# A change to a kernel

A Trainium2 kernel in raw Bass. Each change is traced through the code before it is run; then its result is given, and at the end why.

## The inputs

From the reference program:

~~~python
kernel_name = 'mk_hybrid_d2_jaxref_r8_ea5b22'
~~~

The reference program's inputs, by name, type and shape:

~~~text
L0_attn_a_hidden_states: float32 [2, 1024, 128]
L0_attn_a_attention_mask: float32 [4, 128]
L0_attn_a_rel_embeddings: float32 [64, 128]
L0_attn_a_Wq: float32 [128, 128]
L0_attn_a_bq: float32 [128]
L0_attn_a_Wk: float32 [128, 128]
L0_attn_a_bk: float32 [128]
L0_attn_a_Wv: float32 [128, 128]
L0_attn_a_bv: float32 [128]
L0_attn_a_Wo: float32 [128, 128]
L0_attn_a_bo: float32 [128]
L0_attn_a_ln_scale: float32 [128]
L0_attn_a_ln_bias: float32 [128]
L0_attn_b_Wz: float32 [128, 128]
L0_attn_b_bz: float32 [128]
L0_attn_b_Wx: float32 [128, 128]
L0_attn_b_bx: float32 [128]
L0_attn_b_WB: float32 [128, 16]
L0_attn_b_bB: float32 [16]
L0_attn_b_WC: float32 [128, 16]
L0_attn_b_bC: float32 [16]
L0_attn_b_Wdt: float32 [128, 128]
L0_attn_b_bdt: float32 [128]
L0_attn_b_A_log: float32 [128, 16]
L0_attn_b_Wout: float32 [128, 128]
L0_attn_b_bout: float32 [128]
L0_ffn_wqkv: float32 [2, 128, 1536]
L0_ffn_q_scale: float32 [2, 64]
L0_ffn_k_scale: float32 [2, 64]
L0_ffn_wo: float32 [2, 512, 128]
L0_ffn_ln_g: float32 [2, 128]
L0_ffn_ln_b: float32 [2, 128]
L0_ffn_w1: float32 [2, 128, 682]
L0_ffn_b1: float32 [2, 682]
L0_ffn_w2: float32 [2, 341, 128]
L0_ffn_b2: float32 [2, 128]
L1_attn_a_Wq: float32 [128, 256]
L1_attn_a_Wk: float32 [128, 256]
L1_attn_a_Wv: float32 [128, 256]
L1_attn_a_Wo: float32 [256, 128]
L1_attn_a_lambda_q1: float32 [16, 8]
L1_attn_a_lambda_k1: float32 [16, 8]
L1_attn_a_lambda_q2: float32 [16, 8]
L1_attn_a_lambda_k2: float32 [16, 8]
L1_attn_a_rms_scale: float32 [16]
L1_attn_b_w_qkv: float32 [6, 128, 384]
L1_attn_b_w_out: float32 [6, 128, 128]
L1_attn_b_b_out: float32 [6, 128]
L1_attn_b_gamma: float32 [6, 128]
L1_attn_b_beta: float32 [6, 128]
L1_ffn_w_gate: int32 [384, 128]
L1_ffn_w_up: int32 [384, 128]
L1_ffn_w_down: int32 [128, 384]
~~~

## The kernel

This version passes the check below. Parts that the changes do not touch are left out, as marked.

~~~python
import math
from contextlib import ExitStack, contextmanager
import numpy as np
import concourse.bass as bass
from concourse import mybir
F32 = mybir.dt.float32
BF16 = mybir.dt.bfloat16
I32 = mybir.dt.int32
ALU = mybir.AluOpType
ACT = mybir.ActivationFunctionType
AX = mybir.AxisListType
P = 128
D = 128
TOK = 2048
NT = TOK // P
NCH = TOK // 512
class Stage:
    def __init__(self, nc, tag):
        self.nc, self.tag, self.stack, self.sems = nc, tag, ExitStack(), []
    def sb(self, name, shape, dt=F32):
        return self.stack.enter_context(self.nc.sbuf_tensor(f"{self.tag}_{name}", shape, dt))
    def ps(self, name, shape, dt=F32):
        return self.stack.enter_context(self.nc.psum_tensor(f"{self.tag}_{name}", shape, dt))
    def sem(self, name):
        s = self.nc.alloc_semaphore(name=f"{self.tag}_{name}")
        self.sems.append(s)
        return s
# ... lines 28 to 31 left out
    st = Stage(nc, tag)
# ... lines 33 to 36 left out
def layer_norm(nc, st, x, out, eps, tag=""):
# ... lines 38 to 72 left out
def transpose_all(nc, st, x, xT, ident, pt, tag=""):
    turned = st.sem("turned" + tag)
    kept = st.sem("kept" + tag)
# ... lines 76 to 89 left out
HEADS = 16
HD = D // HEADS
SEQ = 1024
BATCH = TOK // SEQ
QT = SEQ // P
# ... lines 95 to 127 left out
def attn_a(nc, x, d, cst):
    G = BATCH * HEADS
# ... lines 130 to 134 left out
        ident = cst["ident"]
# ... lines 136 to 144 left out
    ident = cst["ident"]
# ... lines 146 to 148 left out
        banks = st.ps("banks", [P, 8, 512])
# ... lines 150 to 170 left out
        loaded = st.sem("loaded")
        filled = st.sem("filled")
# ... lines 173 to 177 left out
        table_mm, table_ready = st.sem("table_mm"), st.sem("table_ready")
# ... lines 179 to 343 left out
def since(eng, sem, value):
    if not isinstance(value, int) or value > 0:
        eng.wait_ge(sem, value)
def attn_a_heads(nc, cst, ctx, vh, qh, kh, tab, win):
    ident = cst["ident"]
    G = BATCH * HEADS
    NSTEP = 2 * QT
    PAIRS = QT // 2
    with stage(nc, "ah") as st:
# ... lines 353 to 360 left out
        probT = st.sb("probT", [P, 2, QT, P])
# ... lines 362 to 366 left out
        rinv = st.sb("rinv", [P, 2, QT])
        masks = st.sb("masks", [P, 2, P])
        scores = st.ps("scores", [P, 2, 2, 512])
        turned = st.ps("turned", [P, QT, P])
# ... lines 371 to 383 left out
        pv_done, out_kept, gathered = st.sem("pv_done"), st.sem("out_kept"), st.sem("gathered")
# ... lines 385 to 390 left out
        with nc.Block() as block:
# ... lines 392 to 420 left out
            def _(pe):
# ... lines 422 to 429 left out
                def base(s):
                    par, t = s // QT, s % QT
                    lo = t * P
# ... lines 433 to 453 left out
                def turn(n, s):
                    pe.wait_ge(probs_ready, n + 1)
                    since(pe, kept_a, n)
                    since(pe, kept_v, n)
                    for kt in range(QT):
                        mm = pe.transpose(turned[:, kt, :], prob[:, s % 2, kt * P:(kt + 1) * P], ident[:])
                    mm.then_inc(probs_turned, 1)
                def times_v(n, s, g):
                    if s % QT == 0:
                        pe.wait_ge(v_placed, g + 1)
                    pe.wait_ge(kept_a, n + 1)
                    pe.wait_ge(kept_v, n + 1)
                    since(pe, out_kept, n)
                    for kt in range(QT):
                        r = kt % 4 * 32
                        mm = pe.matmul(outp[r:r + VCOLS, :], v_s[:, s // QT, kt, :], probT[:, s % 2, kt, :],
                                       start=kt < 4, stop=kt >= 4, tile_position=(0, r), skip_group_check=True)
                    mm.then_inc(pv_done, 1)
# ... lines 472 to 516 left out
            def _(dve):
# ... lines 518 to 540 left out
                def run(i, first, last):
                    for s in range(NSTEP):
# ... lines 543 to 545 left out
                        lo, hi = max(t * P - 64, 0), min(t * P + 192, SEQ)
# ... lines 547 to 596 left out
def attn_a_finish(nc, x, d, cst, xn, ctx):
    ident = cst["ident"]
    with stage(nc, "af") as st:
        wo = st.sb("wo", [D, D])
# ... lines 601 to 604 left out
        banks = st.ps("banks", [P, 4, 512])
        loaded = st.sem("loaded")
        turned, kept, projected = st.sem("turned"), st.sem("kept"), st.sem("projected")
        summed, biased = st.sem("summed"), st.sem("biased")
        scaled, shifted, added = st.sem("scaled"), st.sem("shifted"), st.sem("added")
        with nc.Block() as block:
            @block.sync
            def _(sp):
                sp.dma_start(wo[:], d["L0_attn_a_Wo"]).then_inc(loaded, 16)
                for i, name in enumerate(("bo", "ln_scale", "ln_bias")):
                    src = d["L0_attn_a_" + name].rearrange("(o n) -> o n", o=1).to_broadcast([P, D])
                    sp.dma_start(rows[:, i, :], src).then_inc(loaded, 16)
            @block.tensor
            def _(pe):
                for t in range(NT):
                    b, qt = t // QT, t % QT
                    if t >= 2:
                        pe.wait_ge(kept, t - 1)
                    src = ctx[:, qt, b * HEADS:(b + 1) * HEADS, :].rearrange("p g e -> p (g e)")
                    pe.transpose(banks[:, t % 2, 0:P], src, ident[:]).then_inc(turned, 1)
                    if t == 0:
                        pe.wait_ge(loaded, 64)
                    pe.wait_ge(kept, t + 1)
                    if t >= 2:
                        pe.wait_ge(summed, t - 1)
                    pe.matmul(banks[:, 2 + t % 2, 0:D], ctxT[:, t % 2, :], wo[:], start=True, stop=True).then_inc(projected, 1)
            @block.scalar
            def _(act):
                for t in range(NT):
                    act.wait_ge(turned, t + 1)
                    if t >= 2:
                        act.wait_ge(projected, t - 1)
                    act.activation(ctxT[:, t % 2, :], banks[:, t % 2, 0:P], ACT.Copy).then_inc(kept, 1)
            @block.vector
            def _(dve):
# ... lines 640 to 642 left out
                for t in range(NT):
                    dve.wait_ge(projected, t + 1)
                    dve.wait_ge(biased, t + 1)
                    dve.tensor_tensor(y[:, t, :], banks[:, 2 + t % 2, 0:D], xn[:, t, :], ALU.add).then_inc(summed, 1)
        layer_norm(nc, st, y, z, 1e-7)
        with nc.Block() as block:
            @block.vector
            def _(dve):
                for t in range(NT):
                    dve.tensor_tensor(z[:, t, :], z[:, t, :], rows[:, 1, :], ALU.mult).then_inc(scaled, 1)
                for t in range(NT):
                    dve.wait_ge(scaled, t + 1)
                    dve.tensor_tensor(z[:, t, :], z[:, t, :], rows[:, 2, :], ALU.add).then_inc(shifted, 1)
                for t in range(NT):
                    dve.wait_ge(shifted, t + 1)
                    dve.tensor_tensor(x[:, t, :], x[:, t, :], z[:, t, :], ALU.add).then_inc(added, 1)
FF_DEPTH = 2
FF_HEADS = 8
FF_HD = 64
FF_WIN = 64
FF_INNER = FF_HEADS * FF_HD
FF_PAIRS = FF_INNER // P
HID = int(D * 4 * 2 / 3)
HID_CUT = [(0, 128), (128, 256), (256, HID)]
NEG = -1e30
def ffn_constants():
    f4 = np.float32
    half = np.arange(0, FF_HD, 2, dtype=f4)
    inv_freq = (f4(1.0) / np.power(f4(10000.0), half / f4(FF_HD))).astype(f4)
    t = np.arange(SEQ, dtype=f4)
    freqs = t[:, None] * inv_freq[None, :]
    base = ((half + f4(0.4 * FF_HD)) / f4(1.4 * FF_HD)).astype(f4)
    power = ((t - SEQ // 2) / f4(FF_WIN // 2)).astype(f4)
    scale = np.power(base[None, :], power[:, None]).astype(f4)
# ... lines 677 to 679 left out
    tabs = np.stack([two(cos * scale), signed * two(scale), two(cos / scale), signed / two(scale)]).astype(f4)
    rot = tabs.reshape(4, QT, P, FF_HD).transpose(2, 0, 1, 3)
    m, i = np.arange(P)[None, :], (np.arange(P) % FF_WIN)[:, None]
    allowed = (m <= i + FF_WIN) & (m >= i)
    first = allowed & ((m >= FF_WIN) | (np.arange(P)[:, None] >= FF_WIN))
    mask = np.where(np.stack([allowed, first], axis=1), 0.0, NEG).astype(f4)
    shift = np.zeros((P, 2, P), f4)
    shift[np.arange(P - 1), 0, np.arange(1, P)] = 1
    shift[P - 1, 1, 0] = 1
    return {"rot": np.ascontiguousarray(rot), "local_mask": mask, "shift": shift}
def ffn(nc, x, d, cst, tag):
    with stage(nc, tag) as st:
        u = st.sb("u", [P, NT, D])
        layer_norm(nc, st, x, u, 1e-5)
        with nc.Fori(0, FF_DEPTH) as layer:
            ffn_attention(nc, u, d, cst, layer, tag + "a")
            ffn_glu(nc, u, d, cst, layer, tag + "g")
        added = st.sem("added")
        with nc.Block() as block:
            @block.vector
            def _(dve):
                dve.tensor_tensor(x[:], x[:], u[:], ALU.add).then_inc(added, 1)
def row_of(ap, n):
    return ap.rearrange("(o n) -> o n", o=1).to_broadcast([n, ap.shape[0]])
def ffn_attention(nc, u, d, cst, layer, tag):
    ident, shift = cst["ident"], cst["shift"]
    PAD = FF_WIN
    with stage(nc, tag) as st:
        qT = st.sb("qT", [P, FF_PAIRS, TOK])
        kT = st.sb("kT", [P, FF_PAIRS, PAD + TOK])
        v_own = st.sb("v_own", [P, NT, FF_HEADS, FF_HD + 1])
        v_prev = st.sb("v_prev", [P, NT, FF_HEADS, FF_HD + 1])
# ... lines 712 to 877 stand in the diff
        oTp = st.ps("oTp", [P, 512])
        projp = st.ps("projp", [P, 512])
        loaded, cast = st.sem("loaded"), st.sem("cast")
        scored, max_ready, lessened, probs_ready = (st.sem(n) for n in ("scored", "max_ready", "lessened", "probs_ready"))
        probs_turned, t_kept, pv_done, inverted, o_ready = (st.sem(n) for n in ("probs_turned", "t_kept", "pv_done", "inverted", "o_ready"))
        o_turned, oT_kept, projected, added = (st.sem(n) for n in ("o_turned", "oT_kept", "projected", "added"))
        with nc.Block() as block:
            @block.sync
            def _(sp):
                sp.dma_start(wo[:], d["L0_ffn_wo"][layer].rearrange("(c p) n -> p c n", p=P)).then_inc(loaded, 16)
                sp.dma_start(mask[:], d["local_mask"]).then_inc(loaded, 16)
            @block.tensor
            def _(pe):
                def score(t):
                    if t >= 1:
# ... lines 893 to 901 stand in the diff
                                k0 = t * P + w * FF_WIN
                                mm = pe.matmul(scores[w * 64:w * 64 + 64, b, h4 * P:(h4 + 1) * P],
                                               qT[rows, pair, t * P + w * 64:t * P + w * 64 + 64],
                                               kT[rows, pair, k0:k0 + P], start=False,
                                               stop=h4 == HB - 1, skip_group_check=True)
                    mm.then_inc(scored, 1)
                def turn(t):
                    pe.wait_ge(probs_ready, t + 1)
                    if t >= 1:
                        pe.wait_ge(t_kept, t)
                    for h in range(FF_HEADS):
                        mm = pe.transpose(turned[:, h // HB, h % HB * P:(h % HB + 1) * P], prob[:, t % 2, h, :], ident[:])
# ... lines 914 to 993 stand in the diff
                        mxv = mx[:, t % 2, :].rearrange("p (b h) -> p b h", b=2)
                        dve.tensor_reduce(mxv, sv, AX.X, ALU.max).then_inc(max_ready, 1)
                        dve.wait_ge(max_ready, t + 1)
                        if t >= 2:
                            dve.wait_ge(probs_ready, t - 1)
# ... lines 999 to 1008 stand in the diff
        h = st.sb("h", [P, NT, D])
        hT = st.sb("hT", [D, TOK])
        w1 = st.sb("w1", [D, 2 * HID])
        w2 = st.sb("w2", [P, 3, D])
        b1 = st.sb("b1", [P, 6])
        b2 = st.sb("b2", [P, D])
        affine = st.sb("affine", [D, 2])
        act_g = st.sb("act_g", [P, 2, 3, 512])
        hid = st.sb("hid", [P, 2, 3, 512])
        banks = st.ps("banks", [P, 8, 512])
        loaded = st.sem("loaded")
        shifted, kept, biased = st.sem("shifted"), st.sem("kept"), st.sem("biased")
        turned, hT_ready = st.sem("turned"), st.sem("hT_ready")
        a_done, g_done, gelu_done, hid_done = (st.sem(n) for n in ("a_done", "g_done", "gelu_done", "hid_done"))
        down_done, added = st.sem("down_done"), st.sem("added")
        with nc.Block() as block:
            @block.sync
            def _(sp):
                sp.dma_start(w1[:], d["L0_ffn_w1"][layer]).then_inc(loaded, 16)
                for j, (a, b) in enumerate(HID_CUT):
                    sp.dma_start(w2[0:b - a, j, :], d["L0_ffn_w2"][layer][a:b, :]).then_inc(loaded, 16)
                    for i in range(2):
                        src = d["L0_ffn_b1"][layer][i * HID + a:i * HID + b].rearrange("(p o) -> p o", o=1)
                        sp.dma_start(b1[0:b - a, 3 * i + j:3 * i + j + 1], src).then_inc(loaded, 16)
                sp.dma_start(b2[:], d["L0_ffn_b2"][bass.ts(layer, 1), :].to_broadcast([P, D])).then_inc(loaded, 16)
# ... lines 1034 to 1037 left out
            def _(pe):
                for t in range(NT):
                    if t >= 2:
                        pe.wait_ge(kept, t - 1)
                    first = t % QT == 0
                    mm = pe.matmul(banks[:, t % 2, 0:64], shift[:, 0, :], u[:, t, 64:D], start=True, stop=first)
                    if not first:
                        mm = pe.matmul(banks[:, t % 2, 0:64], shift[:, 1, :], u[:, t - 1, 64:D], start=False, stop=True)
                    mm.then_inc(shifted, 1)
            @block.scalar
            def _(act):
                act.activation(h[:, :, 0:64], u[:, :, 0:64], ACT.Copy)
            @block.vector
            def _(dve):
                for t in range(NT):
                    dve.wait_ge(shifted, t + 1)
                    dve.tensor_copy(h[:, t, 64:D], banks[:, t % 2, 0:64]).then_inc(kept, 1)
        layer_norm(nc, st, h, h, 1e-5)
        with nc.Block() as block:
            @block.tensor
            def _(pe):
                def turn(c):
                    for j in range(4):
                        mm = pe.transpose(banks[:, 6, j * P:(j + 1) * P], h[:, 4 * c + j, :], ident[:])
                    mm.then_inc(turned, 1)
# ... lines 1063 to 1070 left out
                for c in range(NCH):
# ... lines 1072 to 1083 left out
                    if c >= 1:
                        if c >= 2:
                            pe.wait_ge(added, c - 1)
                        down(c - 1)
                pe.wait_ge(added, NCH - 1)
# ... lines 1089 to 1099 left out
            def _(dve):
                b2v = b2[:].rearrange("p (o n) -> p o n", o=1).to_broadcast([P, NT, D])
                dve.tensor_tensor(u[:], u[:], b2v, ALU.add).then_inc(biased, 1)
                def keep_h(c):
                    dve.wait_ge(turned, c + 1)
                    dve.tensor_scalar(hT[:, c * 512:(c + 1) * 512], banks[:, 6, :], affine[:, 0:1], affine[:, 1:2],
                                      ALU.mult, ALU.add).then_inc(hT_ready, 1)
                def add(c):
                    dve.wait_ge(down_done, c + 1)
                    dve.wait_ge(biased, 1)
                    y = banks[:, 7, :].rearrange("p (t n) -> p t n", t=4)
                    dve.tensor_tensor(u[:, 4 * c:4 * c + 4, :], u[:, 4 * c:4 * c + 4, :], y, ALU.add).then_inc(added, 1)
                keep_h(0)
                for c in range(NCH):
                    if c + 1 < NCH:
                        keep_h(c + 1)
                    for j, (a, b) in enumerate(HID_CUT):
# ... lines 1117 to 1120 left out
                        dve.scalar_tensor_tensor(hid[0:b - a, c % 2, j, :], banks[0:b - a, j, :], b1[0:b - a, j:j + 1],
                                                 act_g[0:b - a, c % 2, j, :], ALU.add, ALU.mult).then_inc(hid_done, 1)
# ... lines 1123 to 1125 left out
NSTATE = 16
def attn_b(nc, x, d, cst):
    ident = cst["ident"]
# ... lines 1129 to 1132 left out
        banks = st.ps("banks", [P, 8, 512])
# ... lines 1134 to 1141 left out
def attn_b_prepare(nc, d, xT, banks, z, dt, dtx):
    with stage(nc, "bp") as st:
# ... lines 1144 to 1146 left out
        loaded, projected = st.sem("loaded"), st.sem("projected")
# ... lines 1148 to 1193 left out
def attn_b_scan(nc, d, xT, banks, dt, dtx, y):
    with stage(nc, "bs") as st:
# ... lines 1196 to 1203 left out
        loaded, repeated, a_exp, a_ready = (st.sem(n) for n in ("loaded", "repeated", "a_exp", "a_ready"))
# ... lines 1205 to 1207 left out
        with nc.Block() as block:
# ... lines 1209 to 1215 left out
            def _(pe):
                pe.wait_ge(repeated, 2)
                def project(i, k, bank, sem):
                    for c in range(2):
                        tok = (k // NSTATE) * SEQ + c * 512
                        mm = pe.matmul(banks[:, bank + c, :], wrep[:, i, k % NSTATE, :], xT[:, tok:tok + 512],
                                       start=True, stop=True)
                    mm.then_inc(sem, 1)
# ... lines 1224 to 1231 left out
            def _(act):
# ... lines 1233 to 1235 left out
                for k in range(N):
# ... lines 1237 to 1239 left out
                    act.activation(decay[:, k % 2, :], dt[:, tok:tok + SEQ], ACT.Exp,
                                   scale=a[:, k % NSTATE:k % NSTATE + 1]).then_inc(decay_ready, 1)
            @block.vector
            def _(dve):
                dve.wait_ge(loaded, 80)
                for i in range(2):
                    src = wrow[:, i, :].rearrange("p (n o) -> p n o", o=1).to_broadcast([D, NSTATE, D])
# ... lines 1247 to 1249 left out
                def feed(k):
                    tok, n = (k // NSTATE) * SEQ, k % NSTATE
                    dve.wait_ge(b_done, k + 1)
                    bank = 2 * (k % 2)
# ... lines 1254 to 1264 left out
                def weigh(k):
# ... lines 1266 to 1270 left out
                    bank = 4 + 2 * (k % 2)
# ... lines 1272 to 1293 left out
        loaded, gated, biased, projected, added = (st.sem(n) for n in ("loaded", "gated", "biased", "projected", "added"))
# ... lines 1295 to 1321 left out
DF_HD = 8
DF_V = 2 * DF_HD
LAMBDA_INIT = 0.8
DF_STACK = len(Q_PARTS) * DF_HD
def diff(nc, x, d, cst):
    G = BATCH * HEADS
# ... lines 1328 to 1337 left out
    ident = cst["ident"]
    WD = HEADS * DF_V
    with stage(nc, "dp") as st:
        banks = st.ps("banks", [P, 8, 512])
# ... lines 1342 to 1352 left out
        loaded, projected, evac = st.sem("loaded"), st.sem("projected"), st.sem("evac")
# ... lines 1354 to 1432 left out
def diff_heads(nc, cst, d, ctx, vh, qh, kh, neglam):
    ident = cst["ident"]
    G = BATCH * HEADS
# ... lines 1436 to 1440 left out
        mask = st.sb("mask", [P, P])
        maskb = st.sb("maskb", [P, P], BF16)
        identb = st.sb("identb", [P, P], BF16)
        prob = st.sb("prob", [P, 2, 2, SEQ])
        both = st.sb("both", [P, 2, SEQ])
        probT = st.sb("probT", [P, 2, QT, P])
# ... lines 1447 to 1451 left out
        rinv = st.sb("rinv", [P, 2, QT, 2])
        coef = st.sb("coef", [P, 2])
        scores = st.ps("scores", [P, 2, 2, 512])
        turned = st.ps("turned", [P, QT, P])
        outp = st.ps("outp", [P, 512])
        ctxp = st.ps("ctxp", [P, QT, DF_V])
        mask_loaded, cast = st.sem("mask_loaded"), st.sem("cast")
# ... lines 1459 to 1462 left out
        inverted, coef_ready, combined = st.sem("inverted"), st.sem("coef_ready"), st.sem("combined")
        probs_turned, kept_a, kept_v = st.sem("probs_turned"), st.sem("kept_a"), st.sem("kept_v")
        v_clear, v_placed = st.sem("v_clear"), st.sem("v_placed")
        pv_done, out_kept, gathered, ctx_kept = (st.sem(n) for n in ("pv_done", "out_kept", "gathered", "ctx_kept"))
# ... lines 1467 to 1508 left out
                def turn(n, s, g):
                    t = s % QT
                    pe.wait_ge(combined, n + 1)
                    since(pe, kept_a, n)
                    since(pe, kept_v, late(g, t))
                    for kt in range(t + 1):
                        mm = pe.transpose(turned[:, kt, :], both[:, s % 2, kt * P:(kt + 1) * P], ident[:])
                    mm.then_inc(probs_turned, 1)
                def times_v(n, s, g):
                    t = s % QT
                    if t == 0:
                        pe.wait_ge(v_placed, g + 1)
                    pe.wait_ge(kept_a, n + 1)
                    since(pe, kept_v, late(g, t + 1))
                    since(pe, out_kept, n)
                    for kt in range(t + 1):
                        r = kt % 4 * 32
                        mm = pe.matmul(outp[r:r + VCOLS, 0:P], v_s[:, s // QT, kt, :], probT[:, s % 2, kt, :],
                                       start=kt < 4, stop=kt + 4 > t, tile_position=(0, r), skip_group_check=True)
                    mm.then_inc(pv_done, 1)
# ... lines 1529 to 1650 left out
def diff_finish(nc, x, d, cst, ctx):
    ident = cst["ident"]
    G = BATCH * HEADS
    with stage(nc, "dz") as st:
        sq = st.sb("sq", [P, QT, G, DF_V])
        ms = st.sb("ms", [P, QT, G])
        srow = st.sb("srow", [P, DF_V])
        wo = st.sb("wo", [P, 2, D])
        oT = st.sb("oT", [P, 2, 2, P])
        banks = st.ps("banks", [P, 4, 512])
        loaded, squared, summed, meaned, rooted, inverted, s_ready, scaled, weighted = (st.sem(n) for n in (
            "loaded", "squared", "summed", "meaned", "rooted", "inverted", "s_ready", "scaled", "weighted"))
        turned, kept, projected, added = (st.sem(n) for n in ("turned", "kept", "projected", "added"))
# ... lines 1664 to 1723 left out
    ident = cst["ident"]
# ... lines 1725 to 1731 left out
        banks = st.ps("banks", [P, 8, 512])
        layer_norm(nc, st, x, xn, 1e-5)
        transpose_all(nc, st, xn, xT, ident, banks[:, 0:2, :])
        loaded, w_ready = st.sem("loaded"), st.sem("w_ready")
        u_done, g_done, silu_done, hid_done = (st.sem(n) for n in ("u_done", "g_done", "silu_done", "hid_done"))
        down_done, added = st.sem("down_done"), st.sem("added")
# ... lines 1738 to 1781 left out
                def add(c):
                    dve.wait_ge(down_done, c + 1)
                    y = banks[:, 6 + c % 2, :].rearrange("p (t n) -> p t n", t=4)
                    dve.tensor_tensor(x[:, 4 * c:4 * c + 4, :], x[:, 4 * c:4 * c + 4, :], y, ALU.add).then_inc(added, 1)
# ... lines 1786 to 1802 left out
        added = st.sem("added")
# ... lines 1804 to 1808 left out
    ident = cst["ident"]
    with stage(nc, "ll") as st:
        h = st.sb("h", [P, NT, D])
        hT = st.sb("hT", [D, TOK])
        w = st.sb("w", [D, 3 * D])
        wo = st.sb("wo", [D, D])
# ... lines 1815 to 1823 left out
        banks = st.ps("banks", [P, 8, 512])
        layer_norm(nc, st, y, h, 1e-5)
        loaded, biased = st.sem("loaded"), st.sem("biased")
        turned, hT_ready = st.sem("turned"), st.sem("hT_ready")
# ... lines 1828 to 1830 left out
        v_done, v_kept = st.sem("v_done"), st.sem("v_kept")
        m_done, m_kept, mw_done, mw_kept, out_done, added = (st.sem(n) for n in (
            "m_done", "m_kept", "mw_done", "mw_kept", "out_done", "added"))
# ... lines 1834 to 1851 left out
                def project(b):
                    for c in range(2):
                        cs = slice(b * SEQ + c * 512, b * SEQ + (c + 1) * 512)
                        mm = pe.matmul(banks[:, c, :], w[:, 0:D], hT[:, cs], start=True, stop=True)
                    mm.then_inc(q_done, 1)
                    if b >= 1:
                        pe.wait_ge(k_less, 1)
                    for t in range(QT):
                        tok = b * SEQ + t * P
                        mm = pe.matmul(banks[:, 2 + t // 4, t % 4 * P:(t % 4 + 1) * P], hT[:, tok:tok + P], w[:, D:2 * D],
                                       start=True, stop=True)
                    mm.then_inc(k_done, 1)
                    if b >= 1:
                        pe.wait_ge(v_kept, 1)
                    for c in range(2):
                        cs = slice(b * SEQ + c * 512, b * SEQ + (c + 1) * 512)
                        mm = pe.matmul(banks[:, 4 + c, :], w[:, 2 * D:], hT[:, cs], start=True, stop=True)
                    mm.then_inc(v_done, 1)
# ... lines 1870 to 1954 left out
        ident = stack.enter_context(nc.sbuf_tensor("ident_s", [P, P], F32))
        shift = stack.enter_context(nc.sbuf_tensor("shift_s", [P, 2, P], F32))
        loaded = stack.enter_context(nc.semaphore("stream_loaded"))
        out_stored = stack.enter_context(nc.semaphore("out_stored"))
        cst = {"ident": ident, "shift": shift, "mask_c": d["mask_c"], "mask_p": d["mask_p"],
               "gather8": d["gather8"], "gather16": d["gather16"]}
# ... lines 1961 to 2012 left out
~~~

## The check

Each version is built for the chip and then run in the instruction-level simulator with its race detector on. The run must end, and the outputs must be finite and agree with the reference within bounds. A version can fail by a data race, a semaphore race, a deadlock, NaN or inf, wrong values, a read of memory that it has not written, or a refusal by the build. The simulator fills memory that was never written with NaN and refuses most reads of bytes that still belong to an earlier tile. The race detector takes semaphore waits and drains, with what follows from them, as order. Queue order serves between TensorE's matmuls and transposes, except in the row-tile case below; on another engine it does not order a compute instruction's write after an earlier compute instruction's read, whatever the distance. It also counts as data races, when nothing orders them, two engines on one PSUM bank and 32-partition quadrant, reads included; two matmuls from different row tiles of one tiling mode into one bank and quadrant; and two Pool instructions in which different Q7 cores both read or both write the same 16 partitions, the cores being counted from each operand's start partition. A wait on an engine's compute instruction covers its earlier compute instructions. Most reads of SBUF or PSUM bytes last written under another tensor's name are refused, padding included.

## Change 1, to the kernel above

~~~diff
--- before.py
+++ after.py
@@ -712,166 +712,192 @@
         ffn_qkv(nc, u, d, cst, layer, tag + "q", qT, kT, v_own, v_prev)
         ffn_windows(nc, u, d, cst, layer, tag + "w", qT, kT, v_own, v_prev)
 def ffn_qkv(nc, u, d, cst, layer, tag, qT, kT, v_own, v_prev):
-    ident, shift = cst["ident"], cst["shift"]
+    ident = cst["ident"]
+    QK = (2, FF_HEADS, FF_HD)
     with stage(nc, tag) as st:
         w = st.sb("w", [D, 3 * FF_INNER])
         srow = st.sb("srow", [P, 2, FF_HD])
-        rot = st.sb("rot", [P, 4, QT, FF_HD])
-        hT = st.sb("hT", [D, 2, FF_WIN + P])
-        sq = st.sb("sq", [P, 2, FF_HEADS, FF_HD])
-        norm = st.sb("norm", [P, 2, FF_HEADS])
-        rn = st.sb("rn", [P, 2, FF_HEADS])
-        tc = st.sb("tc", [P, 2, FF_HEADS, FF_HD])
-        ts_ = st.sb("ts", [P, 2, FF_HEADS, FF_HD])
-        banks = st.ps("banks", [P, 8, 512])
+        rot = st.sb("rot", [P, 2, 2, QT, FF_HD])
+        hT = st.sb("hT", [D, TOK])
+        sq = st.sb("sq", [P, 2, *QK])
+        norm = st.sb("norm", [P, 2, 2, FF_HEADS])
+        rn = st.sb("rn", [P, 2, 2, FF_HEADS])
+        tc = st.sb("tc", [P, 3, *QK])
+        ts_ = st.sb("ts", [P, 2, *QK])
+        qk = st.ps("qk", [P, 2, 2, 512])
+        vp = st.ps("vp", [P, 512])
+        hp = st.ps("hp", [P, 512])
+        tp = st.ps("tp", [P, 2, 512])
         loaded, table_ready = st.sem("loaded"), st.sem("table_ready")
-        shifted, h_kept, pad_zero = st.sem("shifted"), st.sem("h_kept"), st.sem("pad_zero")
-        qk_done, v_done, v_kept = st.sem("qk_done"), st.sem("v_done"), st.sem("v_kept")
+        h_turned, h_kept, filled = st.sem("h_turned"), st.sem("h_kept"), st.sem("filled")
+        qk_done, v_done, v_kept, v_moved = (st.sem(n) for n in ("qk_done", "v_done", "v_kept", "v_moved"))
         squared, summed, rooted, clipped, inverted = (st.sem(n) for n in ("squared", "summed", "rooted", "clipped", "inverted"))
-        by_cos, by_sin, rotated, scaled = st.sem("by_cos"), st.sem("by_sin"), st.sem("rotated"), st.sem("scaled")
+        products, rotated, q_scaled, k_scaled = (st.sem(n) for n in ("products", "rotated", "q_scaled", "k_scaled"))
         turned, kept = st.sem("turned"), st.sem("kept")
-        QB, KB, V0, V1, HB, TB = 0, 1, 2, 3, 4, 6
         with nc.Block() as block:
             @block.sync
             def _(sp):
                 sp.dma_start(w[:], d["L0_ffn_wqkv"][layer]).then_inc(loaded, 16)
                 sp.dma_start(srow[:, 0, :], d["L0_ffn_q_scale"][bass.ts(layer, 1), :].to_broadcast([P, FF_HD])).then_inc(loaded, 16)
                 sp.dma_start(srow[:, 1, :], d["L0_ffn_k_scale"][bass.ts(layer, 1), :].to_broadcast([P, FF_HD])).then_inc(loaded, 16)
-                sp.dma_start(rot[:], d["rot"]).then_inc(loaded, 16)
+                sp.dma_start(rot[:], d["rot"].rearrange("p (i c) t e -> p i c t e", c=2)).then_inc(loaded, 16)
+                sp.wait_ge(filled, 4)
+                for c in range(NCH):
+                    sp.wait_ge(v_kept, 4 * c + 4)
+                    lo, hi = 4 * c, 4 * c + 4
+                    end = min(hi, NT - 1)
+                    sp.dma_start(v_prev[FF_WIN:P, lo:hi], v_own[0:FF_WIN, lo:hi]).then_inc(v_moved, 16)
+                    sp.dma_start(v_prev[0:FF_WIN, lo + 1:end + 1], v_own[FF_WIN:P, lo:end]).then_inc(v_moved, 16)
+                sp.wait_ge(v_moved, 32 * NCH)
             @block.tensor
             def _(pe):
+                def turn_h(c):
+                    since(pe, h_kept, 2 * c)
+                    for j in range(4):
+                        mm = pe.transpose(hp[:, j * P:(j + 1) * P], u[:, 4 * c + j, :], ident[:])
+                    mm.then_inc(h_turned, 1)
                 def turn(t):
-                    pe.wait_ge(scaled, 2 * t + 2)
-                    if t >= 1:
-                        pe.wait_ge(kept, 2 * t)
+                    pe.wait_ge(k_scaled, t + 1)
+                    pe.wait_ge(q_scaled, t + 1)
+                    since(pe, kept, 2 * t)
                     for i in range(2):
-                        flat = tc[:, i, :, :].rearrange("p h e -> p (h e)")
+                        flat = tc[:, t % 3, i].rearrange("p h e -> p (h e)")
                         for c in range(FF_PAIRS):
-                            mm = pe.transpose(banks[:, TB + i, c * P:(c + 1) * P], flat[:, c * P:(c + 1) * P], ident[:])
+                            mm = pe.transpose(tp[:, i, c * P:(c + 1) * P], flat[:, c * P:(c + 1) * P], ident[:])
                     mm.then_inc(turned, 1)
-                pe.wait_ge(pad_zero, 4)
+                turn_h(0)
+                pe.wait_ge(loaded, 64)
+                pe.wait_ge(filled, 4)
                 for t in range(NT):
-                    if t >= 1:
-                        pe.wait_ge(h_kept, 2 * t)
-                    first = t % QT == 0
-                    pe.matmul(banks[0:64, HB, 0:P], u[:, t, 0:64], ident[:], start=True, stop=True)
-                    mm = pe.matmul(banks[64:P, HB, 0:P], u[:, t, 64:D], shift[:, 0, :], start=True, stop=first)
-                    if not first:
-                        mm = pe.matmul(banks[64:P, HB, 0:P], u[:, t - 1, 64:D], shift[:, 1, :], start=False, stop=True)
-                    mm.then_inc(shifted, 1)
-                    if t == 0:
-                        pe.wait_ge(loaded, 64)
-                    pe.wait_ge(h_kept, 2 * t + 2)
-                    own, prev = hT[:, t % 2, FF_WIN:FF_WIN + P], hT[:, t % 2, 0:P]
-                    if t >= 1:
-                        pe.wait_ge(by_sin, 2 * t)
-                        pe.wait_ge(squared, t)
-                    pe.matmul(banks[:, QB, :], own, w[:, 0:FF_INNER], start=True, stop=True)
-                    pe.matmul(banks[:, KB, :], own, w[:, FF_INNER:2 * FF_INNER], start=True, stop=True).then_inc(qk_done, 1)
-                    if t >= 1:
-                        pe.wait_ge(v_kept, 2 * t)
-                    pe.matmul(banks[:, V0, :], own, w[:, 2 * FF_INNER:], start=True, stop=True)
-                    pe.matmul(banks[:, V1, :], prev, w[:, 2 * FF_INNER:], start=True, stop=True).then_inc(v_done, 1)
-                    if t >= 1:
-                        turn(t - 1)
+                    own = hT[:, t * P:(t + 1) * P]
+                    if t % 4 == 0:
+                        pe.wait_ge(h_kept, 2 * (t // 4) + 2)
+                    since(pe, products, 3 * (t - 1))
+                    since(pe, squared, t - 1)
+                    for i in range(2):
+                        mm = pe.matmul(qk[:, t % 2, i, :], own, w[:, i * FF_INNER:(i + 1) * FF_INNER], start=True, stop=True)
+                    mm.then_inc(qk_done, 1)
+                    since(pe, v_kept, t)
+                    pe.matmul(vp[:], own, w[:, 2 * FF_INNER:], start=True, stop=True).then_inc(v_done, 1)
+                    if t % 4 == 1 and t // 4 + 1 < NCH:
+                        turn_h(t // 4 + 1)
+                    if t >= 2:
+                        turn(t - 2)
+                turn(NT - 2)
                 turn(NT - 1)
             @block.scalar
             def _(act):
                 def keep(t):
                     act.wait_ge(turned, t + 1)
-                    src = banks[:, TB, :].rearrange("p (c n) -> p c n", c=FF_PAIRS)
-                    act.activation(qT[:, :, t * P:(t + 1) * P], src, ACT.Copy).then_inc(kept, 1)
-                    src = banks[:, TB + 1, :].rearrange("p (c n) -> p c n", c=FF_PAIRS)
-                    act.activation(kT[:, :, PAD_K + t * P:PAD_K + (t + 1) * P], src, ACT.Copy).then_inc(kept, 1)
-                PAD_K = FF_WIN
-                act.wait_ge(pad_zero, 4)
-                for t in range(NT):
-                    act.wait_ge(shifted, t + 1)
+                    for i, (buf, pad) in enumerate(((qT, 0), (kT, FF_WIN))):
+                        src = tp[:, i, :].rearrange("p (c n) -> p c n", c=FF_PAIRS)
+                        act.activation(buf[:, :, pad + t * P:pad + (t + 1) * P], src, ACT.Copy).then_inc(kept, 1)
+                def keep_h(c):
+                    act.wait_ge(h_turned, c + 1)
+                    act.activation(hT[0:64, c * 512:(c + 1) * 512], hp[0:64, :], ACT.Copy).then_inc(h_kept, 1)
+                    n = 512 if (c + 1) * 512 % SEQ else 511
+                    act.activation(hT[64:P, c * 512 + 1:c * 512 + 1 + n], hp[64:P, 0:n], ACT.Copy).then_inc(h_kept, 1)
+                act.wait_ge(filled, 4)
+                keep_h(0)
+                for t in range(NT + 2):
+                    if t < NT:
+                        act.wait_ge(qk_done, t + 1)
+                        since(act, summed, t - 1)
+                        act.activation(sq[:, t % 2].rearrange("p i h e -> p i (h e)"), qk[:, t % 2], ACT.Square).then_inc(squared, 1)
+                    if 1 <= t <= NT:
+                        act.wait_ge(summed, t)
+                        act.activation(norm[:, (t - 1) % 2], norm[:, (t - 1) % 2], ACT.Sqrt).then_inc(rooted, 1)
+                    if t < NT:
+                        act.wait_ge(v_done, t + 1)
+                        act.activation(v_own[:, t, :, 0:FF_HD], vp[:].rearrange("p (h e) -> p h e", h=FF_HEADS),
+                                       ACT.Copy).then_inc(v_kept, 1)
+                        if t % 4 == 1 and t // 4 + 1 < NCH:
+                            keep_h(t // 4 + 1)
                     if t >= 2:
-                        act.wait_ge(v_done, t - 1)
-                    if t >= 1:
-                        act.wait_ge(h_kept, 2 * t)
-                        act.activation(hT[:, t % 2, 0:FF_WIN], hT[:, (t - 1) % 2, P:P + FF_WIN], ACT.Copy).then_inc(h_kept, 1)
-                    else:
-                        act.activation(hT[:, 0, 0:FF_WIN], ident[:, 0:FF_WIN], ACT.Copy, scale=0.0).then_inc(h_kept, 1)
-                    act.activation(hT[:, t % 2, FF_WIN:FF_WIN + P], banks[:, HB, 0:P], ACT.Copy).then_inc(h_kept, 1)
-                    act.wait_ge(qk_done, t + 1)
-                    if t >= 1:
-                        act.wait_ge(summed, t)
-                    act.activation(sq[:].rearrange("p i h e -> p i (h e)"), banks[:, QB:QB + 2, :], ACT.Square).then_inc(squared, 1)
-                    act.wait_ge(summed, t + 1)
-                    act.activation(norm[:], norm[:], ACT.Sqrt).then_inc(rooted, 1)
-                    act.wait_ge(v_done, t + 1)
-                    for bank, buf in ((V0, v_own), (V1, v_prev)):
-                        src = banks[:, bank, :].rearrange("p (h e) -> p h e", h=FF_HEADS)
-                        act.activation(buf[:, t, :, 0:FF_HD], src, ACT.Copy).then_inc(v_kept, 1)
-                    if t >= 1:
-                        keep(t - 1)
-                keep(NT - 1)
+                        keep(t - 2)
             @block.vector
             def _(dve):
                 dve.wait_ge(loaded, 64)
                 half = FF_HD // 2
                 for i in range(2):
                     cosrow = srow[:, i, :].rearrange("p (o e) -> p o e", o=1).to_broadcast([P, QT, FF_HD])
-                    dve.tensor_tensor(rot[:, 2 * i, :, :], rot[:, 2 * i, :, :], cosrow, ALU.mult).then_inc(table_ready, 1)
+                    dve.tensor_tensor(rot[:, i, 0], rot[:, i, 0], cosrow, ALU.mult).then_inc(table_ready, 1)
                     for a, b in ((0, half), (half, 0)):
                         sinrow = srow[:, i, b:b + half].rearrange("p (o e) -> p o e", o=1).to_broadcast([P, QT, half])
-                        dve.tensor_tensor(rot[:, 2 * i + 1, :, a:a + half], rot[:, 2 * i + 1, :, a:a + half], sinrow,
+                        dve.tensor_tensor(rot[:, i, 1, :, a:a + half], rot[:, i, 1, :, a:a + half], sinrow,
                                           ALU.mult).then_inc(table_ready, 1)
                 dve.wait_ge(table_ready, 6)
-                for t in range(NT):
+                def times_cos(t):
                     dve.wait_ge(squared, t + 1)
+                    since(dve, turned, t - 2)
+                    src = qk[:, t % 2].rearrange("p i (h e) -> p i h e", e=FF_HD)
+                    cosb = rot[:, :, 0, t % QT, :].rearrange("p i (o e) -> p i o e", o=1).to_broadcast([P, *QK])
+                    dve.tensor_tensor(tc[:, t % 3], src, cosb, ALU.mult).then_inc(products, 1)
+                def times_sin(t):
+                    since(dve, rotated, 2 * (t - 1))
+                    src = qk[:, t % 2].rearrange("p i (h e) -> p i h e", e=FF_HD)
+                    for a, b in ((0, half), (half, 0)):
+                        sinb = rot[:, :, 1, t % QT, a:a + half].rearrange("p i (o e) -> p i o e", o=1)
+                        dve.tensor_tensor(ts_[:, t % 2, :, :, a:a + half], src[:, :, :, b:b + half],
+                                          sinb.to_broadcast([P, 2, FF_HEADS, half]), ALU.mult).then_inc(products, 1)
+                def clip(t):
+                    dve.wait_ge(rooted, t + 1)
+                    since(dve, q_scaled, t - 1)
+                    since(dve, k_scaled, t - 1)
+                    dve.tensor_scalar(rn[:, t % 2], norm[:, t % 2], 1e-12, None, ALU.max).then_inc(clipped, 1)
+                for t in range(NT + 1):
+                    if t < NT:
+                        times_cos(t)
+                    if t >= 1:
+                        clip(t - 1)
+                    if t < NT:
+                        times_sin(t)
                     if t >= 1:
                         dve.wait_ge(clipped, t)
-                    dve.tensor_reduce(norm[:], sq[:], AX.X, ALU.add).then_inc(summed, 1)
+                        dve.reciprocal(rn[:, (t - 1) % 2], rn[:, (t - 1) % 2]).then_inc(inverted, 1)
+                    if t < NT:
+                        since(dve, clipped, t - 1)
+                        dve.tensor_reduce(norm[:, t % 2], sq[:, t % 2], AX.X, ALU.add).then_inc(summed, 1)
                     if t >= 1:
-                        dve.wait_ge(turned, t)
-                    for i in range(2):
-                        src = banks[:, QB + i, :].rearrange("p (h e) -> p h e", h=FF_HEADS)
-                        cosb = rot[:, 2 * i, t % QT, :].rearrange("p (o e) -> p o e", o=1).to_broadcast([P, FF_HEADS, FF_HD])
-                        dve.tensor_tensor(tc[:, i, :, :], src, cosb, ALU.mult).then_inc(by_cos, 1)
-                        for a, b in ((0, half), (half, 0)):
-                            sinb = rot[:, 2 * i + 1, t % QT, a:a + half].rearrange("p (o e) -> p o e", o=1)
-                            mm = dve.tensor_tensor(ts_[:, i, :, a:a + half], src[:, :, b:b + half],
-                                                   sinb.to_broadcast([P, FF_HEADS, half]), ALU.mult)
-                            if a == 0:
-                                mm.then_inc(by_cos, 1)
-                        mm.then_inc(by_sin, 1)
-                    dve.wait_ge(rooted, t + 1)
-                    dve.tensor_scalar(rn[:], norm[:], 1e-12, None, ALU.max).then_inc(clipped, 1)
-                    dve.wait_ge(clipped, t + 1)
-                    dve.reciprocal(rn[:], rn[:]).then_inc(inverted, 1)
-                    dve.wait_ge(inverted, t + 1)
-                    for i in range(2):
-                        dve.wait_ge(by_sin, 2 * t + i + 1)
-                        dve.wait_ge(by_cos, 4 * t + 2 * i + 2)
-                        dve.tensor_tensor(tc[:, i, :, :], tc[:, i, :, :], ts_[:, i, :, :], ALU.add).then_inc(rotated, 1)
-                    for i in range(2):
-                        dve.wait_ge(rotated, 2 * t + i + 1)
-                        rnb = rn[:, i, :].rearrange("p (h o) -> p h o", o=1).to_broadcast([P, FF_HEADS, FF_HD])
-                        dve.tensor_tensor(tc[:, i, :, :], tc[:, i, :, :], rnb, ALU.mult).then_inc(scaled, 1)
+                        r = t - 1
+                        dve.wait_ge(inverted, r + 1)
+                        dve.wait_ge(rotated, 2 * r + 1)
+                        rnb = rn[:, r % 2, 1, :].rearrange("p (h o) -> p h o", o=1).to_broadcast([P, FF_HEADS, FF_HD])
+                        dve.tensor_tensor(tc[:, r % 3, 1], tc[:, r % 3, 1], rnb, ALU.mult).then_inc(k_scaled, 1)
             @block.gpsimd
             def _(pool):
-                pool.memset(kT[:, :, 0:FF_WIN], 0.0).then_inc(pad_zero, 1)
-                pool.memset(v_own[:, :, :, FF_HD:FF_HD + 1], 1.0).then_inc(pad_zero, 1)
-                pool.memset(v_prev[:, :, :, FF_HD:FF_HD + 1], 1.0).then_inc(pad_zero, 1)
-                pool.memset(sq[:], 0.0).then_inc(pad_zero, 1)
+                pool.memset(kT[:, :, 0:FF_WIN], 0.0).then_inc(filled, 1)
+                pool.memset(v_own[:, :, :, FF_HD:FF_HD + 1], 1.0).then_inc(filled, 1)
+                pool.wait_ge(filled, 2)
+                pool.memset(v_prev[0:FF_WIN, 0], 0.0).then_inc(filled, 1)
+                pool.wait_ge(filled, 3)
+                pool.memset(hT[64:P, :].rearrange("p (b n) -> p b n", n=SEQ)[:, :, 0:1], 0.0).then_inc(filled, 1)
+                for t in range(NT + 1):
+                    if t < NT:
+                        pool.wait_ge(products, 3 * t + 3)
+                        for i in (1, 0):
+                            pool.tensor_tensor(tc[:, t % 3, i], tc[:, t % 3, i], ts_[:, t % 2, i], ALU.add).then_inc(rotated, 1)
+                    if t >= 1:
+                        r = t - 1
+                        pool.wait_ge(rotated, 2 * r + 2)
+                        pool.wait_ge(inverted, r + 1)
+                        rnb = rn[:, r % 2, 0, :].rearrange("p (h o) -> p h o", o=1).to_broadcast([P, FF_HEADS, FF_HD])
+                        pool.tensor_tensor(tc[:, r % 3, 0], tc[:, r % 3, 0], rnb, ALU.mult).then_inc(q_scaled, 1)
 def ffn_windows(nc, u, d, cst, layer, tag, qT, kT, v_own, v_prev):
     ident = cst["ident"]
     HB = FF_HEADS // 2
     with stage(nc, tag) as st:
         wo = st.sb("wo", [P, FF_PAIRS, D])
         mask = st.sb("mask", [P, 2, P])
-        maskb = st.sb("maskb", [P, 2, P], BF16)
+        maskb = st.sb("maskb", [P, 2, HB, P], BF16)
         identb = st.sb("identb", [P, P], BF16)
         mx = st.sb("mx", [P, 2, FF_HEADS])
         less = st.sb("less", [P, 2, FF_HEADS, P])
         prob = st.sb("prob", [P, 2, FF_HEADS, P])
-        probT = st.sb("probT", [P, FF_HEADS, P])
-        rinv = st.sb("rinv", [P, FF_HEADS])
-        o = st.sb("o", [P, FF_HEADS, FF_HD])
-        oT = st.sb("oT", [P, FF_PAIRS, P])
+        probT = st.sb("probT", [P, 2, FF_HEADS, P])
+        rinv = st.sb("rinv", [P, 2, FF_HEADS])
+        o = st.sb("o", [P, 2, FF_HEADS, FF_HD])
+        oT = st.sb("oT", [P, 2, FF_PAIRS, P])
         scores = st.ps("scores", [P, 2, 512])
         turned = st.ps("turned", [P, 2, 512])
         outp = st.ps("outp", [P, 2, 512])
@@ -893,9 +919,8 @@
                         pe.wait_ge(lessened, 2 * t)
                     which = 1 if t % QT == 0 else 0
                     for b in range(2):
-                        for h4 in range(HB):
-                            pe.matmul(scores[:, b, h4 * P:(h4 + 1) * P], identb[:], maskb[:, which, :],
-                                      start=h4 == 0, stop=False, skip_group_check=True)
+                        pe.matmul(scores[:, b, :], identb[:], maskb[:, which].rearrange("p h n -> p (h n)"),
+                                  start=True, stop=False, skip_group_check=True)
                         for h4 in range(HB):
                             rows, pair = slice(b * 64, b * 64 + 64), h4
                             for w in range(2):
@@ -914,80 +939,78 @@
                     mm.then_inc(probs_turned, 1)
                 def times_v(t):
                     pe.wait_ge(t_kept, t + 1)
-                    if t >= 1:
-                        pe.wait_ge(o_ready, 2 * t)
+                    since(pe, o_ready, 2 * t)
                     for h in range(FF_HEADS):
                         slot = h % 2 * HB + h // 2
                         for w, v in ((0, v_prev), (1, v_own)):
                             mm = pe.matmul(outp[w * 64:w * 64 + 64, h // HB, h % HB * 65:h % HB * 65 + 65],
-                                           probT[:, slot, w * 64:w * 64 + 64], v[:, t, h, :], start=True, stop=True)
+                                           probT[:, t % 2, slot, w * 64:w * 64 + 64], v[:, t, h, :], start=True, stop=True)
                     mm.then_inc(pv_done, 1)
-                def project(t):
+                def turn_o(t):
                     pe.wait_ge(o_ready, 2 * t + 2)
-                    if t >= 1:
-                        pe.wait_ge(oT_kept, t)
-                    of = o[:].rearrange("p h e -> p (h e)")
+                    since(pe, oT_kept, t)
+                    of = o[:, t % 2].rearrange("p h e -> p (h e)")
                     for c in range(FF_PAIRS):
                         mm = pe.transpose(oTp[:, c * P:(c + 1) * P], of[:, c * P:(c + 1) * P], ident[:])
                     mm.then_inc(o_turned, 1)
+                def project(t):
                     pe.wait_ge(oT_kept, t + 1)
-                    if t >= 1:
-                        pe.wait_ge(added, t)
+                    since(pe, added, t)
                     for c in range(FF_PAIRS):
-                        mm = pe.matmul(projp[:, 0:D], oT[:, c, :], wo[:, c, :], start=c == 0, stop=c == FF_PAIRS - 1)
+                        mm = pe.matmul(projp[:, 0:D], oT[:, t % 2, c, :], wo[:, c, :], start=c == 0, stop=c == FF_PAIRS - 1)
                     mm.then_inc(projected, 1)
                 pe.wait_ge(cast, 2)
                 pe.wait_ge(loaded, 32)
-                for t in range(NT + 2):
+                for t in range(NT + 4):
                     if t < NT:
                         score(t)
-                    if 2 <= t:
-                        project(t - 2)
+                    if 2 <= t < NT + 2:
+                        times_v(t - 2)
                     if 1 <= t <= NT:
                         turn(t - 1)
-                        times_v(t - 1)
+                    if 3 <= t < NT + 3:
+                        turn_o(t - 3)
+                    if 4 <= t:
+                        project(t - 4)
             @block.scalar
             def _(act):
                 def keep(t):
                     act.wait_ge(probs_turned, t + 1)
-                    if t >= 1:
-                        act.wait_ge(pv_done, t)
-                    act.activation(probT[:], turned[:].rearrange("p b (h n) -> p (b h) n", h=HB), ACT.Copy).then_inc(t_kept, 1)
+                    since(act, pv_done, t - 1)
+                    act.activation(probT[:, t % 2], turned[:].rearrange("p b (h n) -> p (b h) n", h=HB), ACT.Copy).then_inc(t_kept, 1)
                 def keep_o(t):
                     act.wait_ge(o_turned, t + 1)
-                    if t >= 1:
-                        act.wait_ge(projected, t)
-                    act.activation(oT[:].rearrange("p c n -> p (c n)"), oTp[:], ACT.Copy).then_inc(oT_kept, 1)
-                for t in range(NT + 2):
+                    since(act, projected, t - 1)
+                    act.activation(oT[:, t % 2].rearrange("p c n -> p (c n)"), oTp[:], ACT.Copy).then_inc(oT_kept, 1)
+                for t in range(NT + 3):
                     if t < NT:
                         act.wait_ge(lessened, 2 * t + 2)
                         if t >= 2:
                             act.wait_ge(probs_turned, t - 1)
                         act.activation(prob[:, t % 2, :, :], less[:, t % 2, :, :], ACT.Exp, scale=8.0).then_inc(probs_ready, 1)
-                    if 2 <= t:
-                        keep_o(t - 2)
                     if 1 <= t <= NT:
                         keep(t - 1)
+                    if 3 <= t:
+                        keep_o(t - 3)
             @block.vector
             def _(dve):
                 dve.wait_ge(loaded, 32)
-                dve.tensor_copy(maskb[:], mask[:]).then_inc(cast, 1)
+                dve.tensor_copy(maskb[:], mask[:].rearrange("p k (o n) -> p k o n", o=1).to_broadcast([P, 2, HB, P])).then_inc(cast, 1)
                 dve.tensor_copy(identb[:], ident[:]).then_inc(cast, 1)
                 def normalise(t):
                     dve.wait_ge(pv_done, t + 1)
                     sums = outp[:, :, 0:HB * 65].rearrange("p b (h e) -> p b h e", e=65)
-                    if t >= 1:
-                        dve.wait_ge(o_ready, 2 * t)
-                        dve.wait_ge(o_turned, t)
-                    dve.reciprocal(rinv[:].rearrange("p (b h o) -> p b h o", b=2, o=1), sums[:, :, :, 64:65]).then_inc(inverted, 1)
+                    since(dve, o_ready, 2 * (t - 1))
+                    since(dve, o_turned, t - 1)
+                    dve.reciprocal(rinv[:, t % 2].rearrange("p (b h o) -> p b h o", b=2, o=1), sums[:, :, :, 64:65]).then_inc(inverted, 1)
                     dve.wait_ge(inverted, t + 1)
                     for b in range(2):
-                        rb = rinv[:, b * HB:(b + 1) * HB].rearrange("p (h o) -> p h o", o=1).to_broadcast([P, HB, FF_HD])
-                        dve.tensor_tensor(o[:, b * HB:(b + 1) * HB, :], sums[:, b, :, 0:FF_HD], rb, ALU.mult).then_inc(o_ready, 1)
+                        rb = rinv[:, t % 2, b * HB:(b + 1) * HB].rearrange("p (h o) -> p h o", o=1).to_broadcast([P, HB, FF_HD])
+                        dve.tensor_tensor(o[:, t % 2, b * HB:(b + 1) * HB, :], sums[:, b, :, 0:FF_HD], rb, ALU.mult).then_inc(o_ready, 1)
                 def add(t):
                     dve.wait_ge(projected, t + 1)
                     dve.tensor_tensor(u[:, t, :], u[:, t, :], projp[:, 0:D], ALU.add).then_inc(added, 1)
-                for t in range(NT + 2):
+                for t in range(NT + 4):
                     if t < NT:
                         dve.wait_ge(scored, t + 1)
                         sv = scores[:].rearrange("p b (h n) -> p b h n", h=HB)
@@ -999,10 +1022,10 @@
                         for b in range(2):
                             mb = mx[:, t % 2, b * HB:(b + 1) * HB].rearrange("p (h o) -> p h o", o=1).to_broadcast([P, HB, P])
                             dve.tensor_tensor(less[:, t % 2, b * HB:(b + 1) * HB, :], sv[:, b], mb, ALU.subtract).then_inc(lessened, 1)
-                    if 2 <= t:
-                        add(t - 2)
-                    if 1 <= t <= NT:
-                        normalise(t - 1)
+                    if 2 <= t < NT + 2:
+                        normalise(t - 2)
+                    if 4 <= t:
+                        add(t - 4)
 def ffn_glu(nc, u, d, cst, layer, tag):
     ident, shift = cst["ident"], cst["shift"]
     with stage(nc, tag) as st:
~~~

### Trace

1. The diff, hunk by hunk.
- `ffn_qkv` buffers: `rot` becomes `[P,2,2,QT,64]`, `hT` becomes `[D,TOK]`. `sq`, `norm`, `rn` and `ts` get 2 slots, `tc` gets 3. PSUM becomes `qk` (4 banks), `vp`, `hp` (1 each), `tp` (2).
- `ffn_qkv` engines: SP builds `v_prev` by DMA (`v_moved`). PE gains `turn_h`, ACT gains `keep_h`. Pool takes two new memsets, the rotation adds and the q scaling. New semaphores: `v_moved`, `filled`, `h_turned`, `products`, `q_scaled`, `k_scaled`.
- `ffn_windows` buffers: `maskb` gains `HB`. `probT`, `rinv`, `o` and `oT` get 2 slots.
- `score`: one 512-column mask matmul per bank.
- `project` splits into `turn_o` and `project`; the three engine loops are skewed further.
- DVE tail: `normalise(t - 2)`, `add(t - 4)`.

2. Space. PSUM is 4+1+1+2 = 8 banks in `ffn_qkv` and 2+2+2+1+1 = 8 in `ffn_windows`. The new `ffn_qkv` SBUF, in bytes per partition: 6144+512+8192+8192+8192+128+128+12288+8192 = 51968. `qT`, `kT`, `v_own`, `v_prev` take 32768+33792+33280+33280 = 133120. `x`, `u`, `ident`, `shift` add 17920. The visible sum is 203008, about 10 KB under the roughly 208 KiB (212992) that the Trainium skill, "SBUF — State Buffer", calls usable. The allocations of `layer_norm` and of the top level are left out, so the total cannot be formed.

3. Is every byte of `hT` written? Partitions 0:64 get columns 0:2048 from four copies. On partitions 64:128, `n = 512 if (c + 1) * 512 % SEQ else 511` gives 1:513, 513:1024, 1025:1537 and 1537:2048. The memset zeroes columns 0 and 1024. Coverage is complete. The old `shift[p,0,p+1]` matmul gave token j the features of token j−1, zero at a batch start, and the one-column offset does the same.

4. `hT`/`hp` order. `turn_h(c)` waits `h_kept` 2c, so both copies of chunk c−1 have left `hp`. `keep_h(c)` waits `h_turned` c+1. At t=0, 4, 12 PE waits `h_kept` 2, 4, 8. `keep_h(1)` writes from column 512 (low half) and 513 (high half) while PE reads below 512: disjoint. ACT waits `filled` 4 before its first copy.

5. `v_prev`. For c=0: high partitions of tiles 0:4 from low `v_own` 0:4, low partitions 1:5 from high 0:4. For c=3, `end` = 15: low 13:16 from high 12:15. The memset fills low tile 0. All bytes are written, with the ones column copied from `v_own`. `sp.wait_ge(filled, 4)` and `v_kept` 4c+4 order the reads. Eight DMAs give 128 = `32 * NCH`, and only that full count is awaited. Does the zeroed ones column at tile 0 spoil the sum? `first` masks keys below 64 for queries below 64, so those rows carry probability 0, and rows 64:128 hold ones. Tile 8 is masked the same way.

6. Pool cores. The `hT[64:P]` memset has cores 0–3 writing partitions 64–127, which cores 4–7 wrote in the first two memsets. `pool.wait_ge(filled, 3)` precedes it. The following add waits `products` 3, which follows `squared` 1, which follows `act.wait_ge(filled, 4)`. All later Pool operands start at partition 0 and lie in SBUF. The removed `sq` memset is unneeded: `Square` writes each slot whole before the reduce.

7. `qk` banks. At t=2 PE waits `products` 3 and `squared` 1, all readers of step 0. At t=15 it waits 42 and 14, covering step 13. `times_cos(t)` waits `squared` t+1, so DVE reaches those banks after ACT, and `times_sin` follows that wait. ACT's next square reads the other pair. `vp` waits `v_kept` t, `tp` waits `kept` 2t.

8. SBUF slots, write after read.
- `sq`: `summed` t−1 covers reduce t−2.
- `norm`: `clipped` t−1 covers clip t−2, itself behind `rooted`.
- `rn`: `q_scaled` and `k_scaled` r−1 cover both scalings of r−2.
- `ts`: `rotated` 2(t−1) covers both adds of t−2.
- `tc`: `turned` t−2 covers turn t−3; at t=3 that is 1, at t=15 it is 13.

9. Does `rotated` 2r+1 name the k add? `for i in (1, 0)` issues k first, so increment 2r+1 is k, and only Pool increments it. The check lets a wait on a compute instruction cover that engine's earlier compute instructions. The q scaling waits 2r+2 and `inverted` r+1. `turn(t)` waits both scalings at t+1.

10. Progress in `ffn_qkv`. `turn(t - 2)` in PE trip t needs k scaling from DVE trip t−1 and q scaling from Pool trip t−1, whose add needs `products` 3t from DVE trip t−1. That DVE trip needs `squared` t, `rooted` t−1 (ACT trip t−1) and `turned` t−3 (PE trip t−2). At the end, ACT trip 16 roots step 15 before `keep(14)`, DVE trip 16 scales 15, PE turns 15, ACT trip 17 keeps it. No cycle appears.

11. Operands. `tc`, `src`, `cosb` and the halves are `[P,2,8,64]` or `[P,2,8,32]`: three free dims, one PSUM input each. `(i c)` maps old index 2i+c to `rot[:, i, c]`, cosine at c=0. The `v_prev` DMAs are plain fp32 SBUF copies with partitions in dim 0.

12. Mask matmul. It writes 512 fp32 columns, one bank, with `start=True`. It sets the written-bits on all four quadrants, so the `start=False` score matmuls accumulate. `maskb` is written whole before `cast` 2.

13. `ffn_windows` slots. `keep(t)` waits `pv_done` t−1 (reader t−2). `times_v(t)` waits `t_kept` t+1 and `o_ready` 2t, which frees `outp`. `normalise(t)` waits `o_ready` 2(t−1) for `rinv` and `o_turned` t−1 for `o`. `turn_o(t)` waits `oT_kept` t for `oTp`. `keep_o(t)` waits `projected` t−1. `project(t)` waits `added` t for `projp`. Each reuse has its wait.

14. Progress in `ffn_windows`. PE trip T=6 needs `lessened` 12, `t_kept` 5, `o_ready` 8, `probs_ready` 6, `oT_kept` 3 and `added` 2, all from trip 5 or earlier of ACT and DVE. Those engines in trip 6 need PE trip 6 at most, and ACT's exp needs DVE trip 6, which needs only `scored` 7 and `probs_ready` 5. `keep_o(15)` runs at ACT trip 18, `project(15)` and `add(15)` at trip 19, inside both ranges.

15. Weighing. No printed line shows an unordered access, an unwritten read or a cycle. The riskiest new access is the shifted Pool memset of `hT[64:P]`, closed by `pool.wait_ge(filled, 3)` before it and `act.wait_ge(filled, 4)` after it. The open point is SBUF space, with about 10 KB left for unseen tensors. The version is expected to pass; a refusal for space is the next likeliest outcome.

Verdict before the run: it passes the check (chance of passing: 74 in 100).

### Result

The version passed the check.

## Why change 1 passed

A near version failed with a data race:

~~~text
PsumBankConflict: PSUM bank conflict (core 0): Activation READ(ffn0aq_qk) and the earlier DVE READ(ffn0aq_qk) both use PSUM bank 0, partitions 0-31, and nothing orders them: the earlier instruction is DVE instruction #1850 and engine Activation is only synchronized with DVE instructions through #1841.
Prior Instruction I-4531 : DVE TensorTensor out=[dt.float32@ffn0aq_ts_set+32:[[2048, 128], [64, 16], [1, 32]]] in=[dt.float32@ffn0aq_qk_set:[[2048, 128], [64, 16], [1, 32]], dt.float32@ffn0aq_rot_set+544:[[2048, 128], [1024, 2], [0, 8], [1, 32]]] op=AluOpType.mult  update:S[ffn0aq_products]++1
[cut]
~~~

From that version to this one:

~~~diff
--- before.py
+++ after.py
@@ -801,11 +801,12 @@
                 keep_h(0)
                 for t in range(NT + 2):
+                    if t < NT:
+                        act.wait_ge(qk_done, t + 1)
+                        since(act, summed, t - 1)
+                        act.activation(sq[:, t % 2].rearrange("p i h e -> p i (h e)"), qk[:, t % 2], ACT.Square).then_inc(squared, 1)
                     if 1 <= t <= NT:
                         act.wait_ge(summed, t)
                         act.activation(norm[:, (t - 1) % 2], norm[:, (t - 1) % 2], ACT.Sqrt).then_inc(rooted, 1)
                     if t < NT:
-                        act.wait_ge(qk_done, t + 1)
-                        since(act, summed, t - 1)
-                        act.activation(sq[:, t % 2].rearrange("p i h e -> p i (h e)"), qk[:, t % 2], ACT.Square).then_inc(squared, 1)
                         act.wait_ge(v_done, t + 1)
                         act.activation(v_own[:, t, :, 0:FF_HD], vp[:].rearrange("p (h e) -> p h e", h=FF_HEADS),
@@ -828,5 +829,5 @@
                 dve.wait_ge(table_ready, 6)
                 def times_cos(t):
-                    dve.wait_ge(qk_done, t + 1)
+                    dve.wait_ge(squared, t + 1)
                     since(dve, turned, t - 2)
                     src = qk[:, t % 2].rearrange("p i (h e) -> p i h e", e=FF_HD)
@@ -856,5 +857,4 @@
                         dve.reciprocal(rn[:, (t - 1) % 2], rn[:, (t - 1) % 2]).then_inc(inverted, 1)
                     if t < NT:
-                        dve.wait_ge(squared, t + 1)
                         since(dve, clipped, t - 1)
                         dve.tensor_reduce(norm[:, t % 2], sq[:, t % 2], AX.X, ALU.add).then_inc(summed, 1)
~~~

The tightest place is `qk`, which ACT (`ACT.Square`) and DVE (`times_cos`, `times_sin`) both read. The deciding rule comes from the check and from the Trainium skill, "PSUM — Partial Sum Buffer": two engines on one bank and quadrant collide, reads against reads included. The message agrees with the page.

`dve.wait_ge(squared, t + 1)` in `times_cos` puts all three DVE reads of step t after the Square. The next Square on that slot, at step t+2, waits on `qk_done`. The matmuls behind that increment first wait `since(pe, products, 3 * (t - 1))`.

The near version had `dve.wait_ge(qk_done, t + 1)` in `times_cos`, so one increment released both engines onto the same banks. Its `squared` wait stood only before `tensor_reduce`, after the PSUM reads.

I-4531 writes `ts_set+32` from `rot_set+544` (512+32): the second product of `times_sin`, with `t % QT` = 0, in bank 0. The Activation read is the Square, likely of the same step. DVE #1850 lay beyond #1841, the last DVE instruction ACT was synchronized with.

Before the change, the same `squared` wait opened each DVE trip. On the chip: not run.

The trace in hindsight. Step 7 decided it: it quoted the `squared` t+1 wait in `times_cos`, the line whose absence failed the near version. Step 15 ranked the `hT[64:P]` memset as riskiest instead.

Step 14 is false in "DVE trip 6, which needs only `scored` 7 and `probs_ready` 5". The subtractions also wait `max_ready` 7. The rest of that trip waits `pv_done` 5, `o_ready` 6, `o_turned` 3, `inverted` 5 and `projected` 3. No cycle follows from these. The other numbers recount correctly.

Step 2 rested on left-out allocations, the shape of `x` among them. The build settles that doubt: the version fits.

To carry over. When a change re-pipelines a stage in which ScalarE and VectorE both read one PSUM bank and quadrant, check that one reader waits on the other's semaphore or is otherwise ordered behind it. Both waiting on the matmul's semaphore leaves two reads of one bank and quadrant unordered.
